# A change to a kernel

A Trainium2 kernel in raw Bass. Each change is traced through the code before it is run; then its result is given, and at the end why.

## The inputs

From the reference program:

~~~python
kernel_name = 'mk_flamingo_gated_d4_seqx_r8_8a6472'
~~~

The reference program's inputs, by name, type and shape:

~~~text
x: float32 [4, 512, 128]
ctx_1024: float32 [4, 77, 128]
mask_BxSxS2_bk0: bool [4, 512, 77]
mask_Bx1x1xS2_bf1: bool [4, 1, 1, 77]
g_xattn: float32 [4]
g_ffn: float32 [4]
L0_xattn_Wq: float32 [128, 128]
L0_xattn_bq: float32 [128]
L0_xattn_Wk: float32 [128, 128]
L0_xattn_bk: float32 [128]
L0_xattn_Wv: float32 [128, 128]
L0_xattn_bv: float32 [128]
L0_xattn_Wo: float32 [128, 128]
L0_xattn_bo: float32 [128]
L0_ffn_router_w: float32 [128, 8]
L0_ffn_router_b: float32 [8]
L0_ffn_expert_w: float32 [8, 128, 128]
L0_ffn_expert_b: float32 [8, 128]
L1_xattn_Wq: float32 [128, 128]
L1_xattn_Wk: float32 [128, 128]
L1_xattn_Wv: float32 [128, 128]
L1_xattn_gq: float32 [128]
L1_xattn_bq: float32 [128]
L1_xattn_gk: float32 [128]
L1_xattn_bk: float32 [128]
L1_xattn_gv: float32 [128]
L1_xattn_bv: float32 [128]
L1_ffn_gate_w: float32 [8, 128]
L1_ffn_wg: float32 [8, 512, 128]
L1_ffn_bg: float32 [8, 512]
L1_ffn_wi: float32 [8, 512, 128]
L1_ffn_bi: float32 [8, 512]
L1_ffn_wo: float32 [8, 128, 512]
L1_ffn_bo: float32 [8, 128]
L2_xattn_Wq: float32 [128, 1024]
L2_xattn_bq: float32 [1024]
L2_xattn_Wk: float32 [128, 1024]
L2_xattn_bk: float32 [1024]
L2_xattn_Wv: float32 [128, 1024]
L2_xattn_bv: float32 [1024]
L2_xattn_Wo: float32 [1024, 128]
L2_xattn_bo: float32 [128]
L2_ffn_g1: float32 [128]
L2_ffn_Wq: float32 [128, 128]
L2_ffn_Wdkv: float32 [128, 64]
L2_ffn_Wuk: float32 [64, 128]
L2_ffn_Wuv: float32 [64, 128]
L2_ffn_Wo: float32 [128, 128]
L2_ffn_g2: float32 [128]
L2_ffn_gate_w: float32 [128, 8]
L2_ffn_w1: float32 [8, 128, 256]
L2_ffn_w2: float32 [8, 256, 128]
L3_xattn_w_q: float32 [128, 128]
L3_xattn_b_q: float32 [128]
L3_xattn_w_k: float32 [128, 128]
L3_xattn_b_k: float32 [128]
L3_xattn_w_v: float32 [128, 128]
L3_xattn_b_v: float32 [128]
L3_xattn_w_o: float32 [128, 128]
L3_xattn_b_o: float32 [128]
L3_ffn_Wp1: float32 [128, 128]
L3_ffn_bp1: float32 [128]
L3_ffn_Wp2: float32 [128, 8]
L3_ffn_bp2: float32 [8]
L3_ffn_W1: float32 [8, 128, 256]
L3_ffn_b1: float32 [8, 256]
L3_ffn_W2: float32 [8, 256, 128]
L3_ffn_b2: float32 [8, 128]
L3_ffn_Wo: float32 [128, 128]
L3_ffn_bo: float32 [128]
~~~

## The kernel

This version passes the check below. Parts that the changes do not touch are left out, as marked.

~~~python
import numpy as np
import concourse.bass as bass
from concourse import mybir
from contextlib import ExitStack
F32 = mybir.dt.float32
BF16 = mybir.dt.bfloat16
F16 = mybir.dt.float16
I32 = mybir.dt.int32
U8 = mybir.dt.uint8
ALU = mybir.AluOpType
ACT = mybir.ActivationFunctionType
AX = mybir.AxisListType
B, S, D = 4, 512, 128
KEYS = 77
H, HD = 16, 8
HD2 = 64
P = 128
TB = S // P
NT = B * TB
HK = H * KEYS
CK = B * KEYS
NC = -(-HK // P)
LAST = HK - (NC - 1) * P
E = 8
HID1 = 512
HID2 = 256
J1, J2 = HID1 // P, HID2 // P
# ... lines 28 to 31 left out
BANK = 512
# ... lines 33 to 39 stand in the diff
TURNED = {X0: 1, F0: 1, X1: 2, F1: 1, X2: 1, MLA: 1, MOE: 1, X3: 1, F3: 1}
def before(table, s, kv):
# ... lines 42 to 48 stand in the diff
KV_SB0 = {X0: 0, X2: 2, X3: 2 + H}
FOLD = {X0: 0, X1: 1, X3: 2}
# ... lines 51 to 57 stand in the diff
        self.k = k
        self.n = k if g is None else g * u + k
        self.group = k // TB if g is None else (g + k // TB if u == TB else None)
    def slot(self, m):
# ... lines 62 to 78 left out
class Chain:
    def __init__(self, eng, sem, base=0):
        self.eng, self.sem, self.base, self.k = eng, sem, base, 0
    def link(self, ins):
        self.k += 1
        ins.then_inc(self.sem, 1)
        self.eng.wait_ge(self.sem, self.base + self.k)
GROUPS = {
# ... lines 87 to 93 stand in the diff
          ("wp1", D), ("bp1", 1), ("wp2", E), ("bp2", E), ("3fwo", D), ("3fbo", D)],
# ... lines 95 to 98 left out
for _g, _items in GROUPS.items():
    _start = _at
    for _n, _w in _items:
        PLACE[_n] = (_at, _w)
# ... lines 103 to 109 stand in the diff
            return ctx.enter_context(nc.sbuf_tensor(name, shape, dt))
        def sem(name):
            return ctx.enter_context(nc.semaphore(name))
        W = sb("W", [P, PACKED])
        def w(name, rows=P):
            a, n = PLACE[name]
            return W[0:rows, a:a + n]
        x = sb("x", [P, NT, D])
        FT = sb("FT", [P, B * S])
# ... lines 119 to 123 left out
        KBD = sb("KBD", [P, B, HK])
        VW = sb("VW", [P, B, NC, D])
        VBD = sb("VBD", [P, HK])
# ... lines 127 to 136 stand in the diff
        tg = sb("tg", [P, 8])
        stats = sb("stats", [P, NT, 6])
# ... lines 139 to 148 left out
        rec = sb("rec", [P, TB])
# ... lines 150 to 156 stand in the diff
        att_flat = att[:, :, :].rearrange("p a n -> p (a n)")
        wT_s = att_flat[0:E, 2 * HK:2 * HK + B * S].rearrange("e (i p) -> e i p", p=P)
        wT_c = PT[0:E, 0, 0:TB, :]
        G = att[:, :, :].rearrange("p a n -> p (a n)")[:, 0:12 * NT * E].rearrange("p (k t e) -> p k t e", k=12, e=E)
        xn_at = (xn_s, PT[:, 1, 4:8, :])
# ... lines 162 to 168 left out
        vT2 = att[:, 2:4, :].rearrange("p a n -> p (a n)").rearrange("p (c n) -> p c n", n=CK)
        VWT = U[:, 4096:4096 + B * HK].rearrange("p (b n) -> p b n", b=B)
# ... lines 171 to 180 stand in the diff
        mneg = C[:, 0:NT * KEYS].rearrange("p (t k) -> p t k", k=KEYS)
# ... lines 182 to 194 left out
        sg = att_flat[:, R0:R0 + 2 * S].rearrange("p (a n) -> p a n", a=2)
# ... lines 196 to 206 stand in the diff
        s_stats, s_aggr, s_ve, s_rstd, s_xn = map(sem, ("stats_done", "aggregated", "var_eps", "rstd_done", "normed"))
        turned, turned_sb = sem("turned"), sem("turned_copied")
        x_new = sem("x_new")
        gate_chain, exp_gate = sem("gate_chain"), sem("exp_gate")
        router_ps = sem("router_ps")
        w_ready, wT_ps, wT_sb, wb_ps = sem("w_ready"), sem("wT_ps"), sem("wT_sb"), sem("wb_ps")
# ... lines 213 to 216 left out
        kbd, vbd, vw_ps, vw_sb, vw_bo = map(sem, ("kbd_done", "vbd_done", "vw_ps", "vw_sb", "vw_bo"))
# ... lines 218 to 226 left out
        v_chain, v_split = sem("v_chain"), sem("v_split")
        mla_ps, v_ps, mla_sb = sem("mla_ps"), sem("v_ps"), sem("mla_sb")
        e0_staged, e0_ps, e0_read, e0_summed = map(sem, ("e0_staged", "e0_ps", "e0_read", "e0_summed"))
        up_ps, silu, gated, down_ps = map(sem, ("up_ps", "silu", "gated", "down_ps"))
# ... lines 231 to 237 stand in the diff
        def tiles_before(s):
# ... lines 239 to 247 left out
        def tok(b, i, n=1):
            return bass.ds(b * TB + i, n)
        def cols(b, n=S):
            return bass.ds(b * n, n)
# ... lines 252 to 270 left out
        def _(sp):
            for sm, n in CREDITS:
                sp.sem_inc(sm, n)
            def load(dst, src, g):
                sp.dma_start(dst, src).then_inc(ld[g], 16)
# ... lines 276 to 278 left out
            for g in "bcde":
                a, z = WIDTH[g]
                load(W[:, a:z], packed[:, a:z], g)
# ... lines 282 to 290 stand in the diff
            sp.wait_ge(x_new, XNEW0[MLA])
            load(U[:, 4096:4096 + E * SEL], w_ffn3, "f3")
            for b in range(B):
                sp.wait_ge(x_new, XNEW0[F3] + b + 1)
# ... lines 295 to 298 left out
        def _(pe):
# ... lines 300 to 306 left out
            def turn(nth, rounds, rows=P, s=None, b=0):
                pe.wait_ge(s_xn, TB * rounds)
                two = s is not None and turn_bank(s, 1) != 7
# ... lines 310 to 317 stand in the diff
                first = B if s == MLA else 0
                ahead = 1 if turn_bank(s, 1) != 7 else 0
                if s in WARM:
                    pe.wait_ge(turned_sb, TURN0[s] + 1)
# ... lines 322 to 337 left out
            def weighted_bias(n, rows):
                pe.wait_ge(w_ready, n + 1)
                for b in range(B):
                    for i in range(TB):
                        t = pe.transpose(ps[0:E, 2 + b, i * P:(i + 1) * P], w_all[:, b * TB + i, :], ident)
                    t.then_inc(wT_ps, 1)
                for b in range(B):
                    pe.wait_ge(wT_sb, n * B + b + 1)
                    for i in range(TB):
                        t = mm(ps[:, 2 + b, i * D:(i + 1) * D], wT_s[:, b * TB + i, :], rows, start=True, stop=True)
                    t.then_inc(wb_ps, 1)
# ... lines 349 to 410 left out
            def cross(s):
# ... lines 412 to 457 left out
                else:
                    pe.wait_ge(vw_sb, FOLD[s] * B + 3)
                if s == X2:
                    pe.wait_ge(bf_done, 3)
# ... lines 462 to 515 stand in the diff
                mm(ps[:, 6, :], w("0wq"), xnT_s[:, :], start=True, stop=True).then_inc(q_ps, 1)
# ... lines 517 to 538 left out
            for b in range(B):
# ... lines 540 to 547 stand in the diff
            pe.wait_ge(ld["d"], 16)
            def latents(b):
                turned_copied(MLA, b)
                mm(ps[:, 6, :], w("mwq"), xnT_s[:, :], start=True, stop=True).then_inc(mla_ps, 1)
# ... lines 552 to 589 left out
            def weigh(t):
                n = t.n
                b, h = batch_and_head(t)
                pe.wait_ge(m_summed, n + 1)
                for c, (i, j) in enumerate(BLOCKS):
                    if c % 4 == 0:
                        pe.wait_ge(m_probsT, n * 3 + c // 4 + 4)
                    for half in range(2):
                        q = mm(ps[:, 7, i * PIECES * VE:(i + 1) * PIECES * VE], PH[:, t.slot(2), half, c, :],
                               values_of(b, j, h), start=(j == 0 and half == 0), stop=(j == i and half == 1))
                q.then_inc(m_attn, 1)
# ... lines 601 to 606 left out
            for b in range(B):
# ... lines 608 to 610 left out
                           start=True, stop=True)
# ... lines 612 to 618 stand in the diff
                if b >= 3:
                    pe.wait_ge(roped, b - 2)
                mm(ps[:, 3 + b % 3, :], w("rot"), FT[:, b * S:(b + 1) * S], start=True, stop=True).then_inc(rot_ps, 1)
# ... lines 622 to 659 left out
        def _(act):
# ... lines 661 to 739 left out
            def gate_exp(n, chain, src, dst):
                act.wait_ge(gate_chain, chain)
                go(dst, src, ACT.Exp).then_inc(exp_gate, 1)
            def copy_wT(n):
                for b in range(B):
# ... lines 745 to 766 stand in the diff
                act.wait_ge(q_ps, b + 1)
                go(FT[:, cols(b)], ps[:, 6, :], ACT.Identity, bias=w("0b")[:, 0:1]).then_inc(q_sb, 1)
# ... lines 769 to 787 left out
            act.wait_ge(turned_sb, TURN0[X1] + 2 * B + 1)
            cross(X1, 1.0)
            starts(act, F1)
# ... lines 791 to 798 stand in the diff
            act.wait_ge(turned_sb, TURN0[X2] + B + 1)
            cross(X2, HD2 ** -0.5)
            starts(act, MLA)
            act.wait_ge(ld["d"], 16)
# ... lines 803 to 834 left out
            for b in range(B):
# ... lines 836 to 838 left out
                go(oT_s[b % 2][:, :], ps[:, b, :], ACT.Copy).then_inc(ot_sb, 1)
            starts(act, MOE)
# ... lines 841 to 847 stand in the diff
                act.wait_ge(q_ps, b + 2 * B + 1)
                go(FT[:, cols(b)], ps[:, 6, :], ACT.Identity, bias=w("3b")[:, 0:1]).then_inc(q_sb, 1)
# ... lines 850 to 864 left out
            def result3(t):
                act.wait_ge(r3_ps, t.n + 1)
                wait(act, o3_ps, t.n)
                go(r_s[:, :, :].rearrange("p i d -> p (i d)"), ps[:, 2, :], ACT.Identity,
                   bias=sel[:, t.slot(2), SEL - 1:SEL]).then_inc(r3_sb, 1)
            skewed_loop(act, [(gelu3, 0), (result3, 1)], B, 2)
        @block.gpsimd
# ... lines 872 to 877 stand in the diff
                at = slice(b * TB, (b + 1) * TB)
                tt(out[:, at], var[:, at], minus_half[:, :], ALU.pow).then_inc(s_rstd, 1)
# ... lines 880 to 908 left out
            pool.wait_ge(ld["m1"], 16)
            pool.tensor_scalar(C[:, 0:NT * KEYS], mask_u8[:, :], 1.0e9, -1.0e9, ALU.mult, ALU.add).then_inc(mneg_set, 1)
            roots(F0)
            values_and_roots(X1)
# ... lines 913 to 918 stand in the diff
            roots(MLA)
# ... lines 920 to 942 left out
        def _(dve):
# ... lines 944 to 961 left out
            def normed(n, n_turn, src, dst, b, rms=None, rows=P):
                dve.wait_ge(s_rstd, n + 1)
                if n_turn is not None:
                    wait(dve, turned, n_turn)
                for i in range(TB):
                    k = b * TB + i
                    if rms is not None:
                        ts(dst(i), src(i), rms[0:rows, k:k + 1], None, ALU.mult).then_inc(s_xn, 1)
                    else:
                        ts(dst(i), src(i), mv[0:rows, k, 0:1], rstd[0:rows, k:k + 1], ALU.subtract, ALU.mult)\
                            .then_inc(s_xn, 1)
            def xn_of(nth, rows=P):
                return lambda i: xn_at[nth % 2][0:rows, i, :]
            def rows_of(t, b):
                return lambda i: t[:, b * TB + i, :]
            def moments_of_x(s, first=0):
                for b in range(first, B):
                    moments(ROUND0[s] + b, rows_of(x, b), b)
# ... lines 980 to 986 stand in the diff
            def row(t, b, i):
                return t[:, tok(b, i), :].rearrange("p t d -> p (t d)")
            def block_keys(s):
                starts(dve, s)
                dst = KBD[:, :, :].rearrange("p b (h k) -> p b h k", k=KEYS)
# ... lines 992 to 1045 left out
                def update(t):
                    dve.wait_ge(attn_out, t.n + n0 + 3)
                    xt = x[:, bass.ds(t.n, 1), :].rearrange("p t d -> p (t d)")
                    stt(xt, ps[:, 6 + t.slot(2), 0:D], tg[:, LAYER[s]:LAYER[s] + 1], xt, ALU.mult, ALU.add)\
                        .then_inc(x_new, 1)
# ... lines 1051 to 1058 left out
            def gate(s, n, base, tanh):
# ... lines 1060 to 1100 left out
                if tanh is not None:
# ... lines 1102 to 1109 stand in the diff
                for b in range(B):
# ... lines 1111 to 1153 stand in the diff
            norm_x(X0)
# ... lines 1155 to 1196 left out
            cross(X1)
# ... lines 1198 to 1205 stand in the diff
            for u in range(1, 3 * H, 2):
# ... lines 1207 to 1267 left out
            for b in range(B):
# ... lines 1269 to 1271 left out
                if b >= 1:
                    dve.wait_ge(x_new, XNEW0[MLA] + b)
                    moments(ROUND0[MOE] + b - 1, rows_of(y, b - 1), b - 1, rms=b + 2)
            starts(dve, MOE)
# ... lines 1276 to 1282 stand in the diff
            dve.wait_ge(ld["rope"], 16)
            dve.wait_ge(kv_ps, KV_PS0[X3] + 3)
# ... lines 1285 to 1355 left out
def _pack(i):
    f = np.float32
    ident = np.eye(P, dtype=f)
# ... lines 1359 to 1365 left out
    v = {
        "ident": ident,
        "hm": (np.arange(P)[:, None] // HD == np.arange(H)[None, :]).astype(f),
        "desc": np.tile(np.arange(E, 0, -1, dtype=f), (P, 1)),
# ... lines 1370 to 1375 left out
        "0eb": _pad(i["L0_ffn_expert_b"]), "0rw": i["L0_ffn_router_w"], "0rb": _rows(i["L0_ffn_router_b"]),
# ... lines 1377 to 1382 stand in the diff
        "mwq": i["L2_ffn_Wq"], "mwd": i["L2_ffn_Wdkv"], "mwuk": _pad(i["L2_ffn_Wuk"]), "mwuv": _pad(i["L2_ffn_Wuv"]),
# ... lines 1384 to 1394 left out
    return np.ascontiguousarray(np.concatenate([v[n] for n in order], 1))
# ... lines 1396 to 1401 left out
def kernel(**inputs):
# ... lines 1403 to 1405 left out
    def up(a):
        return a.transpose(2, 0, 1).reshape(D, -1)
    def down(a):
        e, h, d = a.shape
        return a.reshape(e, h // P, P, d).transpose(2, 0, 1, 3).reshape(P, -1)
    def cols_of(a):
        e, h = a.shape
        return a.reshape(e, h // P, P).transpose(2, 0, 1)
# ... lines 1414 to 1421 stand in the diff
                               2).reshape(P, -1),
# ... lines 1423 to 1427 left out
    nc = _bacc.Bacc("TRN2", target_bir_lowering=False, num_devices=1)
# ... lines 1429 to 1435 stand in the diff
~~~

## The check

Each version is built for the chip and then run in the instruction-level simulator with its race detector on. The run must end, and the outputs must be finite and agree with the reference within bounds. A version can fail by a data race, a semaphore race, a deadlock, NaN or inf, wrong values, a read of memory that it has not written, or a refusal by the build. The simulator fills memory that was never written with NaN and refuses most reads of bytes that still belong to an earlier tile.

## Change 1, to the kernel above

~~~diff
--- before.py
+++ after.py
@@ -33,7 +33,15 @@
 NEG = -3.0e38
 SEL = HID2 + J2 + J2 * D + 1
 TOP1, TOP2, TOP2N = 8, 19, 18
+RANKS = 21
 LN_EPS, RMS_EPS = 1e-5, 1e-6
+K2 = 2
+SLOTS = NT * P * K2 // P + E - 1
+EXPERT = 2 * HID1 + 2 * J1 + HID1
+GATED = 2 * HID1 + 2 * J1
+LOADS = 13
+MAGIC = 8388608.0
+RING = 4
 X0, F0, X1, F1, X2, MLA, MOE, X3, F3 = range(9)
 KV1 = 2
 ROUNDS = {X0: 1, F0: 1, X1: 2, F1: 1, X2: 1, MLA: 2, MOE: 1, X3: 1, F3: 1}
@@ -42,7 +50,7 @@
     return sum(B * table[i] for i in range(s)) + (kv if s > X1 else 0)
 ROUND0 = {s: before(ROUNDS, s, KV1) + (KV1 if s == X1 else 0) for s in range(9)}
 TURN0 = {s: before(TURNED, s, KV1) + (KV1 if s == X1 else 0) for s in range(9)}
-X_NEW = {X0: NT, F0: B + NT, X1: NT, F1: B + NT * E, X2: NT, MLA: B, MOE: NT * E, X3: B + NT, F3: B}
+X_NEW = {X0: NT, F0: B + NT, X1: NT, F1: 2 * B, X2: NT, MLA: B, MOE: NT * E, X3: B + NT, F3: B}
 XNEW0 = {s: 2 + sum(X_NEW[i] for i in range(s)) for s in range(10)}
 LAYER = {X0: 0, X1: 1, X2: 2, X3: 3}
 KV_PS0 = {X0: 0, X1: 2, X2: 3, X3: 3 + H}
@@ -51,7 +59,7 @@
 WARM = {F1: 10, MLA: 18, MOE: 10, F3: 10}
 WARM_FOLD = 4
 EARLY = 3
-UNIT0 = {F1: 0, MOE: B * E * J1}
+UNIT0 = 2
 BLOCKS = [(i, j) for i in range(TB) for j in range(i + 1)]
 class Tile:
     def __init__(self, g, u, k):
@@ -87,7 +95,8 @@
     "a": [("ident", P), ("hm", H), ("desc", E), ("gates", 8), ("ctxT", CK),
           ("0wq", D), ("0wk", D), ("0wv", D), ("0wo", D), ("0b", 3), ("0bo", D)],
     "b": [("0we", E * D), ("0eb", D), ("0rw", E), ("0rb", E),
-          ("1wq", D), ("1wkv", 2 * D), ("1gb", 6), ("1gw", E), ("1bo", D)],
+          ("1wq", D), ("1wkv", 2 * D), ("1gb", 6), ("1gw", E), ("1bo", D), ("below", P), ("lane", P), ("step", NT), ("tile", SLOTS),
+          ("token", NT), ("spare", 1), ("again", E * NT), ("one", 1)],
     "c": [("2wqT", 8 * D), ("2wk", 8 * D), ("2wv", 8 * D), ("2wo", 8 * D), ("2b", 24), ("2bo", D), ("2cm", KEYS)],
     "d": [("mwq", D), ("mwd", LAT), ("mwuk", D), ("mwuv", D), ("mwo", D), ("mg", 2), ("mgw", E), ("mcm", P)],
     "e": [("3wq", D), ("3wk", D), ("3wv", D), ("3wo", D), ("3b", 3), ("3bo", D), ("rot", P),
@@ -103,7 +112,7 @@
         _at += _w
     WIDTH[_g] = (_start, _at)
 PACKED = _at
-def build(nc, x_in, packed, w_ffn1, w_moe, w_ffn3, rope, mask1, mask3, out):
+def build(nc, x_in, packed, w_ffn1, w_moe, w_ffn3, rope, mask1, mask3, normed1, sums1, out):
     ctx = ExitStack()
     with ctx:
         def sb(name, shape, dt=F32):
@@ -127,10 +136,9 @@
         att = sb("att", [P, 4, HK])
         PT = sb("PT", [P, 2, NC, P])
         C = sb("C", [P, B * HK])
-        U = sb("U", [P, 3 * E * HID1])
+        U = sb("U", [P, E * EXPERT])
         mask_u8 = sb("mask_u8", [P, NT * KEYS], U8)
         mask3_u8 = sb("mask3_u8", [P, CK], U8)
-        bo3 = sb("bo3", [P, D])
         identb = sb("identb", [P, P], BF16)
         cmaskb = sb("cmaskb", [P, HK], BF16)
         diagb = sb("diagb", [P, P], BF16)
@@ -150,7 +158,6 @@
         o_sum = sb("o_sum", [P, TB, VE])
         w_all = sb("w_all", [P, NT, E])
         w_c = sb("w_c", [P, TB, E])
-        G3 = sb("G3", [P, 6, B, E])
         hp_s = sb("hp_s", [P, B])
         chosen = sb("chosen", [P, B], I32)
         r_s = PT[:, 0, 0:TB, :]
@@ -171,10 +178,28 @@
         y = U[:, 9100:9100 + NT * D].rearrange("p (t d) -> p t d", d=D)
         cosT = U[:, 11264:11264 + S]
         sinT = U[:, 11264 + S:11264 + 2 * S]
-        WG1 = U[:, 0:E * HID1].rearrange("p (e n) -> p e n", e=E)
-        WI1 = U[:, E * HID1:2 * E * HID1].rearrange("p (e n) -> p e n", e=E)
-        WO1 = U[:, 2 * E * HID1:3 * E * HID1].rearrange("p (e j d) -> p e j d", e=E, d=D)
-        bgi = sb("bgi", [P, 2, E, J1])
+        W1E = U[:, :].rearrange("p (e n) -> p e n", e=E)
+        KBD_flat = KBD[:, :, :].rearrange("p b n -> p (b n)")
+        VW_flat = VW[:, :, :, :].rearrange("p b c n -> p (b c n)")
+        xn1 = KBD_flat[:, 0:NT * D].rearrange("p (t d) -> p t d", d=D)
+        picked = KBD_flat[:, NT * D:NT * D + RING * D].rearrange("p (r d) -> p r d", d=D)
+        pickedT = KBD_flat[:, NT * D + RING * D:NT * D + (RING + 2) * D].rearrange("p (r d) -> p r d", d=D)
+        result = KBD_flat[:, NT * D + (RING + 2) * D:NT * D + (2 * RING + 2) * D].rearrange("p (r d) -> p r d", d=D)
+        lanes = C[:, 0:K2 * NT * P].rearrange("p (n l) -> p n l", l=P)
+        entries = VW_flat[:, 0:K2 * NT * 3 * SLOTS].rearrange("p (n q j) -> p n q j", n=K2 * NT, q=3)
+        back = (KBD_flat[:, 0:NT * D].rearrange("p (t d) -> p t d", d=D),
+                VW_flat[:, 0:NT * D].rearrange("p (t d) -> p t d", d=D))
+        sg1 = FT[:, 0:2 * HID1].rearrange("p (a n) -> p a n", a=2)
+        hh1 = FT[:, 2 * HID1:4 * HID1].rearrange("p (a n) -> p a n", a=2)
+        chosen1 = att[:, :, :].rearrange("p a n -> p (a n)")[:, 12 * NT * E:12 * NT * E + 2 * EXPERT]\
+            .rearrange("p (a n) -> p a n", a=2)
+        zeros = C[:, B * HK - D:B * HK]
+        fits = VBD[:, 0:E * NT].rearrange("p (e t) -> p e t", e=E)
+        ranks = VBD[:, E * NT:2 * E * NT].rearrange("p (e t) -> p e t", e=E)
+        rk = VBD[:, 2 * E * NT:2 * E * NT + 7 * K2 * NT].rearrange("p (k n) -> p k n", k=7)
+        counts = VBD[:, 512:512 + 4 * E].rearrange("p (k e) -> p k e", k=4)
+        plan = VBD[:, 544:544 + 3 * SLOTS].rearrange("p (q j) -> p q j", q=3)
+        src_row, dst_row, owner = (VBD[:, 704 + k * SLOTS:704 + (k + 1) * SLOTS].bitcast(I32) for k in range(3))
         W1M = U[:, 0:E * HID2].rearrange("p (e n) -> p e n", e=E)
         W2M = U[:, E * HID2:2 * E * HID2].rearrange("p (e j d) -> p e j d", e=E, d=D)
         W3F = U[:, 4096:4096 + E * SEL].rearrange("p (e n) -> p e n", e=E)
@@ -196,11 +221,13 @@
         hh = att_flat[:, R0 + 2 * S:R0 + 4 * S].rearrange("p (a n) -> p a n", a=2)
         sel = att[:, 0:2, 0:SEL]
         hh3 = att_flat[:, 2 * HK:2 * HK + 2 * J2 * S].rearrange("p (a f n) -> p a f n", a=2, f=J2)
+        bo3 = att_flat[:, 2 * HK + 2 * J2 * S + 6 * B * E:2 * HK + 2 * J2 * S + 6 * B * E + D]
+        G3 = att_flat[:, 2 * HK + 2 * J2 * S:2 * HK + 2 * J2 * S + 6 * B * E].rearrange("p (k b e) -> p k b e", k=6, e=E)
         wide = PT[:, :, 0:E, :]
         hsum = PT[:, :, E, :]
         ps = ctx.enter_context(nc.psum_tensor("ps", [P, 8, BANK], F32))
         flat = ps[:, :, :].rearrange("p b n -> p (b n)")
-        ld = {g: sem(f"loaded_{g}") for g in list(GROUPS) + ["x", "f1", "bgi", "moe", "f3", "rope", "m1", "m3"]}
+        ld = {g: sem(f"loaded_{g}") for g in list(GROUPS) + ["x", "f1", "moe", "f3", "rope", "m1", "m3", "sums"]}
         consts = sem("consts")
         tanh_done = sem("tanh_done")
         bf_done = sem("bf_done")
@@ -231,7 +258,16 @@
         pol, pol_sb, sel_done, sel_chain = sem("pol"), sem("pol_sb"), sem("sel_done"), sem("sel_chain")
         h3_ps, h3_sb, r3_ps, r3_sb, o3_ps = map(sem, ("h3_ps", "h3_sb", "r3_ps", "r3_sb", "o3_ps"))
         stored, scratch_w = sem("stored"), sem("w_staged")
-        CREDITS = [(turned, 1), (turned_sb, 1), (vw_ps, 2), (vw_sb, 1), (e0_ps, 2), (e0_read, 2), (e0_summed, 2), (gated, 2), (down_ps, 2),
+        zeroed, rank_chain, counted, rank_ps = sem("zeroed"), sem("rank_chain"), sem("counted"), sem("rank_ps")
+        lanes_set, weighed, entered, plan_ps = sem("lanes_set"), sem("weighed"), sem("entered"), sem("plan_ps")
+        planned, owned, xn_out, sum_base = sem("planned"), sem("owned"), sem("xn_out"), sem("sum_base")
+        got = [sem(f"got{r}") for r in range(RING)]
+        got_ps, got_sb = sem("got_ps"), sem("got_sb")
+        gi_set, wo_set = sem("gi_set"), sem("wo_set")
+        gi_ps, silu1, gated1, out_ps, out_sb = sem("gi_ps"), sem("silu1"), sem("gated1"), sem("out_ps"), sem("out_sb")
+        added = [sem(f"added{a}") for a in range(2)]
+        summed = [sem(f"summed{b}") for b in range(B)]
+        CREDITS = [(turned, 1), (turned_sb, 1), (vw_ps, 2), (vw_sb, 1), (e0_ps, 2), (e0_read, 2), (e0_summed, 2), (up_ps, 2), (silu, 2), (down_ps, 4),
                    (m_expd, 4), (m_probsT, 3), (m_normed, 1), (m_summed, 1), (m_scores, 8), (m_probsT_ps, 6), (m_attn, 2),
                    (x_new, 2), (scores, 2), (scores_read, 1), (shifted, 1), (expd, 2), (probs, 2), (probsT_ps, 6),
                    (probsT, 3), (attn_out, 2)]
@@ -282,9 +318,23 @@
                 if g == "b":
                     load(mask_u8[:, :].rearrange("p (t k) -> p t k", k=KEYS),
                          mask1.bitcast(U8).rearrange("(t p k) -> p t k", p=P, k=KEYS), "m1")
-                    load(U[:, :], w_ffn1[:, 0:3 * E * HID1], "f1")
-                    load(bgi[:, :, :, :].rearrange("p a e j -> p (a e j)"), w_ffn1[:, 3 * E * HID1:], "bgi")
+                    load(U[:, :], w_ffn1, "f1")
             load(mask3_u8[:, :], mask3, "m3")
+            sp.wait_ge(zeroed, 1)
+            load(sums1[1].rearrange("(t p) d -> p t d", p=P), zeros[:, :].unsqueeze(1).to_broadcast([P, NT + 1, D]), "sums")
+            load(sums1[0][NT * P:(NT + 1) * P, :], zeros[:, :], "sums")
+            for b in range(B):
+                sp.wait_ge(s_xn, TB * (ROUND0[F1] + b + 1))
+                sp.dma_start(normed1[b * S:(b + 1) * S, :].rearrange("(t p) d -> p t d", p=P),
+                             xn1[:, b * TB:(b + 1) * TB, :]).then_inc(xn_out, 16)
+            sp.wait_ge(x_new, XNEW0[F1] + B)
+            sp.dma_start(sums1[0][0:NT * P, :].rearrange("(t p) d -> p t d", p=P), x[:, :, :]).then_inc(sum_base, 16)
+            for a in range(2):
+                sp.wait_ge(added[a], 16 * len(range(a, SLOTS, 2)))
+            for b in range(B):
+                for a in range(2):
+                    sp.dma_start(back[a][:, b * TB:(b + 1) * TB, :],
+                                 sums1[a][b * S:(b + 1) * S, :].rearrange("(t p) d -> p t d", p=P)).then_inc(summed[b], 16)
             sp.wait_ge(x_new, XNEW0[X2])
             load(U[:, 0:2 * E * HID2], w_moe, "moe")
             load(U[:, 11264:11264 + 2 * S], rope, "rope")
@@ -310,8 +360,8 @@
                 pe.wait_ge(turned_sb, nth if two else nth + 1)
                 bank = 7 if s is None else turn_bank(s, b)
                 for i in range(TB):
-                    t = pe.transpose(ps[:, bank, i * rows:(i + 1) * rows], xn_at[nth % 2][0:rows, i, :],
-                                     ident[0:rows, 0:rows])
+                    src = xn1[:, b * TB + i, :] if s == F1 else xn_at[nth % 2][0:rows, i, :]
+                    t = pe.transpose(ps[:, bank, i * rows:(i + 1) * rows], src, ident[0:rows, 0:rows])
                 t.then_inc(turned, 1)
             def prepare(s, after):
                 starts(pe, s)
@@ -462,54 +512,87 @@
                 if s == X3:
                     pe.wait_ge(nb_set, 1)
                 skewed_loop(pe, [(score, 0), (late_fold, 0), (product, 3), (turn_probs, 2)], NT, TB)
-            def experts(s, J, wg, wi, wo):
-                units = E * J
-                u0 = UNIT0[s]
-                bias = 1 if s == F1 else 0
-                per = E * TB + bias
-                x0 = XNEW0[s]
+            def experts():
+                units = E * J2
+                per = E * TB
+                x0 = XNEW0[MOE]
                 pe.wait_ge(x_new, x0)
                 def chunk(c):
                     def up(u):
-                        e, j = divmod(u, J)
-                        if s == F1:
-                            pe.wait_ge(gated, c * units + u0 + u + 1)
-                        else:
-                            pe.wait_ge(silu, c * units + u0 + u - 1)
-                        t = mm(ps[:, u % 2, :], wg[:, e, j * P:(j + 1) * P], FT[:, cols(c)], start=True, stop=True)
-                        if wi is not None:
-                            t = mm(ps[:, 2 + u % 2, :], wi[:, e, j * P:(j + 1) * P], FT[:, cols(c)],
-                                   start=True, stop=True)
-                        t.then_inc(up_ps, 1)
+                        e, j = divmod(u, J2)
+                        pe.wait_ge(silu, c * units + UNIT0 + u + 1)
+                        mm(ps[:, u % 2, :], W1M[:, e, j * P:(j + 1) * P], FT[:, cols(c)], start=True, stop=True)\
+                            .then_inc(up_ps, 1)
                     def down(u):
-                        e, j = divmod(u, J)
-                        if s == F1:
-                            pe.wait_ge(gated, c * units + u0 + u + 3)
-                        else:
-                            pe.wait_ge(silu, c * units + u0 + u + 1)
+                        e, j = divmod(u, J2)
+                        pe.wait_ge(silu, c * units + UNIT0 + u + 3)
                         if j == 0:
-                            pe.wait_ge(x_new, c * per + (bias if e >= 2 else 0) + (e - 1) * TB + x0)
+                            pe.wait_ge(x_new, c * per + (e - 1) * TB + x0)
                         for i in range(TB):
-                            t = mm(ps[:, 4 + e % 2, i * D:(i + 1) * D], hh[:, u % 2, i * P:(i + 1) * P], wo[:, e, j, :],
-                                   start=(j == 0 and i == 0), stop=(j == J - 1 and i == TB - 1))
+                            t = mm(ps[:, 4 + e % 2, i * D:(i + 1) * D], hh[:, u % 2, i * P:(i + 1) * P], W2M[:, e, j, :],
+                                   start=(j == 0 and i == 0), stop=(j == J2 - 1 and i == TB - 1))
                         t.then_inc(down_ps, 1)
                     up(0)
                     for u in range(1, units):
                         up(u)
-                        if s == F1 and u == 1:
-                            pe.wait_ge(scratch_w, c + 1)
-                            for i in range(TB):
-                                t = pe.transpose(ps[0:E, 6, i * P:(i + 1) * P], w_c[:, i, :], ident)
-                            t.then_inc(wT_ps, 1)
                         down(u - 1)
-                        if s == F1 and u == 2:
-                            pe.wait_ge(wT_sb, c + B + 1)
-                            for i in range(TB):
-                                t = mm(ps[:, 7, i * D:(i + 1) * D], wT_c[:, i, :], w("1bo", E), start=True, stop=True)
-                            t.then_inc(wb_ps, 1)
                     down(units - 1)
                 with pe.Fori(0, B) as c:
                     chunk(c)
+            def dispatch():
+                pe.wait_ge(counted, 1)
+                totals = ranks[:, :, NT - 1]
+                mm(ps[:, 0, 0:E], w("below"), totals, start=True, stop=True)
+                mm(ps[:, 0, E:2 * E], w("one").to_broadcast([P, P]), totals, start=True, stop=True).then_inc(rank_ps, 1)
+                weighted_bias(1, w("1bo", E))
+                for n in range(K2 * NT):
+                    if n == 0:
+                        pe.wait_ge(entered, 1)
+                        pe.wait_ge(weighed, 1)
+                    if n % NT == 0:
+                        pe.wait_ge(lanes_set, n // NT + 1)
+                    t = mm(ps[:, 1, 0:3 * SLOTS], lanes[:, n, :], entries[:, n, :, :].rearrange("p q j -> p (q j)"),
+                           start=(n == 0), stop=(n == K2 * NT - 1))
+                t.then_inc(plan_ps, 1)
+                pe.wait_ge(x_new, XNEW0[F1] + B)
+            def routed():
+                def turn_rows(j):
+                    pe.wait_ge(got[j % RING], 16 * (j // RING + 1))
+                    if j >= 2:
+                        pe.wait_ge(got_sb, j - 1)
+                    if j == 0:
+                        pe.wait_ge(planned, 1)
+                    pe.transpose(ps[:, j % 2, 0:P], picked[:, j % RING, :], ident).then_inc(got_ps, 1)
+                def up(j):
+                    k = j % 2
+                    pe.wait_ge(got_sb, j + 1)
+                    pe.wait_ge(gi_set, j + 1)
+                    if j >= 2:
+                        pe.wait_ge(gated1, (j - 1) * J1)
+                    for a in range(2):
+                        for c in range(J1):
+                            at = a * HID1 + c * P
+                            t = mm(ps[:, 2 + 2 * k + a, c * P:(c + 1) * P], chosen1[:, k, at:at + P], pickedT[:, k, :],
+                                   start=True, stop=True)
+                        t.then_inc(gi_ps, 1)
+                def down(j):
+                    k = j % 2
+                    pe.wait_ge(wo_set, j + 1)
+                    if j >= 2:
+                        pe.wait_ge(out_sb, j - 1)
+                    for c in range(J1):
+                        pe.wait_ge(gated1, j * J1 + c + 1)
+                        at = GATED + c * D
+                        t = mm(ps[:, 6 + k, 0:D], hh1[:, k, c * P:(c + 1) * P], chosen1[:, k, at:at + D],
+                               start=(c == 0), stop=(c == J1 - 1))
+                    t.then_inc(out_ps, 1)
+                for t in range(SLOTS + 2):
+                    if t < SLOTS:
+                        turn_rows(t)
+                    if 0 <= t - 1 < SLOTS:
+                        up(t - 1)
+                    if 0 <= t - 2 < SLOTS:
+                        down(t - 2)
             keys_values(X0)
             def q0(b):
                 turned_copied(X0, b)
@@ -540,8 +623,8 @@
                 turn(TURN0[X1] + B + b, ROUND0[X1] + B + b + 1)
             cross(X1)
             prepare(F1, lambda b: route(F1, b, w("1gw")))
-            pe.wait_ge(ld["f1"], 16)
-            experts(F1, J1, WG1, WI1, WO1)
+            dispatch()
+            routed()
             keys_values(X2)
             prepare(X2, None)
             cross(X2)
@@ -612,7 +695,7 @@
                 t.then_inc(yo_ps, 1)
             prepare(MOE, lambda b: route(MOE, b, w("mgw")))
             pe.wait_ge(ld["moe"], 16)
-            experts(MOE, J2, W1M, None, W2M)
+            experts()
             keys_values(X3)
             def rotate(b):
                 pe.wait_ge(q_sb, b + B + 1)
@@ -745,22 +828,41 @@
                     act.wait_ge(wT_ps, n * B + b + 1)
                     go(wT_s[:, b * TB:(b + 1) * TB, :].rearrange("e i p -> e (i p)"), ps[0:E, 2 + b, :], ACT.Copy)\
                         .then_inc(wT_sb, 1)
-            def hidden(s, J, dst):
-                units = E * J
-                u0 = UNIT0[s]
+            def hidden():
+                units = E * J2
                 with act.Fori(0, B) as c:
                     for u in range(units):
-                        e, j = divmod(u, J)
-                        if s == F1 and u == 2:
-                            act.wait_ge(wT_ps, c + B + 1)
-                            go(wT_c.rearrange("e i p -> e (i p)"), ps[0:E, 6, :], ACT.Copy).then_inc(wT_sb, 1)
-                        act.wait_ge(up_ps, c * units + u0 + u + 1)
-                        if s == F1:
-                            act.wait_ge(gated, c * units + u0 + u + 1)
-                            go(dst[:, u % 2, :], ps[:, u % 2, :], ACT.Silu, bias=bgi[:, 0, e, j:j + 1]).then_inc(silu, 1)
-                        else:
-                            act.wait_ge(down_ps, c * units + u0 + u + 1)
-                            go(dst[:, u % 2, :], ps[:, u % 2, :], ACT.Silu).then_inc(silu, 1)
+                        act.wait_ge(up_ps, c * units + UNIT0 + u + 1)
+                        act.wait_ge(down_ps, c * units + UNIT0 + u + 1)
+                        go(hh[:, u % 2, :], ps[:, u % 2, :], ACT.Silu).then_inc(silu, 1)
+            def routed():
+                def rows(j):
+                    act.wait_ge(got_ps, j + 1)
+                    if j >= 2:
+                        act.wait_ge(gi_ps, 2 * (j - 1))
+                    go(pickedT[:, j % 2, :], ps[:, j % 2, 0:P], ACT.Copy).then_inc(got_sb, 1)
+                def swish(j):
+                    k = j % 2
+                    act.wait_ge(gi_ps, 2 * j + 1)
+                    act.wait_ge(gi_set, j + 1)
+                    for c in range(J1):
+                        if j >= 2:
+                            act.wait_ge(gated1, (j - 2) * J1 + c + 1)
+                        at = 2 * HID1 + c
+                        go(sg1[:, k, c * P:(c + 1) * P], ps[:, 2 + 2 * k, c * P:(c + 1) * P], ACT.Silu,
+                           bias=chosen1[:, k, at:at + 1]).then_inc(silu1, 1)
+                def weigh(j):
+                    act.wait_ge(out_ps, j + 1)
+                    if j >= RING:
+                        act.wait_ge(added[j % 2], 16 * ((j - RING) // 2 + 1))
+                    go(result[:, j % RING, :], ps[:, 6 + j % 2, 0:D], ACT.Copy, scale=plan[:, 2, j:j + 1]).then_inc(out_sb, 1)
+                for t in range(SLOTS + 2):
+                    if t < SLOTS:
+                        rows(t)
+                    if 0 <= t - 1 < SLOTS:
+                        swish(t - 1)
+                    if 0 <= t - 2 < SLOTS:
+                        weigh(t - 2)
             keys_values(X0)
             for b in range(B):
                 turned_copy(X0, b, 0, [(xnT_s[:, :], None, None)])
@@ -791,8 +893,9 @@
             for b in range(B):
                 turned_copy(F1, b, 0, [(FT[:, cols(b)], None, None)])
             gate_exp(1, TOP1 + 12, G[:, 10, :, 0:1], G[:, 11, :, 0:1])
-            act.wait_ge(ld["bgi"], 16)
-            hidden(F1, J1, sg)
+            copy_wT(1)
+            act.wait_ge(planned, 1)
+            routed()
             keys_values(X2)
             for b in range(B):
                 turned_copy(X2, b, 0, [(FT[:, cols(b)], None, None)])
@@ -841,7 +944,7 @@
             for b in range(B):
                 turned_copy(MOE, b, 0, [(FT[:, cols(b)], w("mg")[:, 1:2], None)])
             gate_exp(2, TOP1 + TOP2 + 12, G[:, 10, :, 0:1], G[:, 11, :, 0:1])
-            hidden(MOE, J2, hh)
+            hidden()
             keys_values(X3)
             for b in range(B):
                 turned_copy(X3, b, 0, [(xnT_s[:, :], None, None)])
@@ -872,6 +975,7 @@
         def _(pool):
             tt = pool.tensor_tensor
             pool.memset(minus_half[:, :], -0.5).then_inc(consts, 1)
+            pool.memset(zeros[:, :], 0.0).then_inc(zeroed, 1)
             pool.wait_ge(consts, 1)
             def root(n, b, var=ve, out=rstd):
                 pool.wait_ge(s_ve, n + 1)
@@ -913,6 +1017,30 @@
             roots(X1, 1)
             cross(X1)
             roots(F1)
+            pool.wait_ge(rank_chain, RANKS)
+            tt(entries[:, :, 2, :], entries[:, :, 0, :], rk[:, 5, :].unsqueeze(2).to_broadcast([P, K2 * NT, SLOTS]),
+               ALU.mult).then_inc(weighed, 1)
+            pool.wait_ge(planned, 1)
+            pool.wait_ge(xn_out, 16 * B)
+            def pick(j):
+                if j >= RING:
+                    pool.wait_ge(got_ps, j - RING + 1)
+                pool.indirect_dma_start(picked[:, j % RING, :], None, normed1,
+                                        bass.IndirectOffsetOnAxis(src_row[:, j:j + 1], 0)).then_inc(got[j % RING], 16)
+            def give(j):
+                pool.wait_ge(out_sb, j + 1)
+                if j >= 2:
+                    pool.wait_ge(added[j % 2], 16 * (j // 2))
+                pool.indirect_dma_start(sums1[j % 2], bass.IndirectOffsetOnAxis(dst_row[:, j:j + 1], 0),
+                                        result[:, j % RING, :], None, compute_op=ALU.add).then_inc(added[j % 2], 16)
+            for j in range(RING):
+                pick(j)
+            pool.wait_ge(ld["sums"], 32)
+            pool.wait_ge(sum_base, 16)
+            for j in range(SLOTS):
+                give(j)
+                if j + RING < SLOTS:
+                    pick(j + RING)
             roots(X2)
             cross(X2)
             starts(pool, MLA)
@@ -980,7 +1108,10 @@
             def norm_x(s, first=0):
                 moments_of_x(s, first)
                 for b in range(B):
-                    normed(ROUND0[s] + b, TURN0[s] + b, rows_of(x, b), xn_of(TURN0[s] + b), b)
+                    if s == F1:
+                        normed(ROUND0[s] + b, None, rows_of(x, b), rows_of(xn1, b), b)
+                    else:
+                        normed(ROUND0[s] + b, TURN0[s] + b, rows_of(x, b), xn_of(TURN0[s] + b), b)
             def norm_y(s, n, rms):
                 for b in range(B):
                     normed(n + b, TURN0[s] + b, rows_of(y, b), xn_of(TURN0[s] + b), b, rms=rms)
@@ -1102,8 +1233,8 @@
                     c.link(ts(one(5), one(5), tanh, None, ALU.mult))
                 c.link(tt(one(6), ex, one(5), ALU.mult))
                 c.link(tt(g(7), oh1, wide_(one(5)), ALU.mult))
-                c.link(tt(g(8), g(8), wide_(one(6)), ALU.mult))
-                tt(w_all[:, :, :], g(7), g(8), ALU.add).then_inc(w_ready, 1)
+                c.link(tt(g(9), g(8), wide_(one(6)), ALU.mult))
+                tt(w_all[:, :, :], g(7), g(9), ALU.add).then_inc(w_ready, 1)
                 dve.wait_ge(w_ready, n + 1)
                 assert c.k == (TOP2 if s == F1 else TOP2N), c.k
             def add_weighted_bias(n):
@@ -1111,43 +1242,125 @@
                     dve.wait_ge(wb_ps, n * B + b + 1)
                     xb = x[:, tok(b, 0, TB), :]
                     tt(xb, xb, ps[:, 2 + b, :].rearrange("p (i d) -> p i d", d=D), ALU.add).then_inc(x_new, 1)
-            def experts(s, J, acc):
-                units = E * J
-                u0 = UNIT0[s]
-                bias = 1 if s == F1 else 0
-                per = E * TB + bias
-                x0 = XNEW0[s]
-                w0 = 0 if s == F1 else B
-                dve.wait_ge(w_ready, 3 if s == MOE else 2)
+            def experts():
+                units = E * J2
+                per = E * TB
+                x0 = XNEW0[MOE]
+                dve.wait_ge(w_ready, 3)
                 with dve.Fori(0, B) as c:
                     dve.wait_ge(x_new, c * per + x0)
                     v.tensor_copy(w_c[:, :, :], w_all[:, tok(c, 0, TB), :]).then_inc(scratch_w, 1)
-                    dve.wait_ge(scratch_w, c + w0 + 1)
-                    def gate_unit(u):
-                        e, j = divmod(u, J)
-                        dve.wait_ge(silu, c * units + u0 + u + 1)
-                        dve.wait_ge(down_ps, c * units + u0 + u + 1)
-                        stt(hh[:, u % 2, :], ps[:, 2 + u % 2, :], bgi[:, 1, e, j:j + 1], sg[:, u % 2, :],
-                            ALU.add, ALU.mult).then_inc(gated, 1)
-                    def add_expert(e):
-                        dve.wait_ge(down_ps, c * units + u0 + (e + 1) * J + 2)
-                        if s == F1 and e == 0:
-                            dve.wait_ge(wb_ps, c + B + 1)
-                            xb = x[:, tok(c, 0, TB), :]
-                            tt(xb, xb, ps[:, 7, :].rearrange("p (i d) -> p i d", d=D), ALU.add).then_inc(x_new, 1)
-                        if e + bias >= 1:
-                            dve.wait_ge(x_new, c * per + bias + e * TB + x0)
+                    dve.wait_ge(scratch_w, c + 1)
+                    for e in range(E):
+                        dve.wait_ge(down_ps, c * units + UNIT0 + (e + 1) * J2 + 2)
+                        if e >= 1:
+                            dve.wait_ge(x_new, c * per + e * TB + x0)
                         for i in range(TB):
-                            a = row(acc, c, i)
+                            a = row(y, c, i)
                             stt(a, ps[:, 4 + e % 2, i * D:(i + 1) * D], w_c[:, i, e:e + 1], a, ALU.mult, ALU.add)\
                                 .then_inc(x_new, 1)
-                    for e in range(E):
-                        for j in range(J):
-                            if s == F1:
-                                gate_unit(e * J + j)
-                            if j == 0 and e > 0:
-                                add_expert(e - 1)
-                    add_expert(E - 1)
+            def dispatch():
+                c = Chain(dve, rank_chain)
+                both = G[:, 5:9:3, :, :]
+                c.link(tt(fits[:, :, :], G[:, 5, :, :].rearrange("p t e -> p e t"),
+                          G[:, 8, :, :].rearrange("p t e -> p e t"), ALU.add))
+                flat_of = lambda a: a.rearrange("p e t -> p (e t)")
+                v.tensor_tensor_scan(flat_of(ranks), w("again"), flat_of(fits), 0.0, ALU.mult, ALU.add)\
+                    .then_inc(counted, 1)
+                dve.wait_ge(counted, 1)
+                dve.wait_ge(rank_ps, 1)
+                c.link(tt(fits[:, :, :], ps[:, 0, E:2 * E].unsqueeze(2).to_broadcast([P, E, NT]),
+                          w("step").unsqueeze(1).to_broadcast([P, E, NT]), ALU.is_gt))
+                c.link(v.tensor_reduce(counts[:, 0, :], fits[:, :, :], AX.X, ALU.add))
+                c.link(v.tensor_tensor_scan(counts[:, 1, :], w("one").to_broadcast([P, E]), counts[:, 0, :], 0.0,
+                                            ALU.mult, ALU.add))
+                c.link(tt(counts[:, 2, :], counts[:, 1, :], counts[:, 0, :], ALU.subtract))
+                c.link(stt(counts[:, 3, :], counts[:, 2, :], float(P), ps[:, 0, 0:E], ALU.mult, ALU.add))
+                c.link(stt(fits[:, :, :], ranks[:, :, :], -1.0, counts[:, 3, :].unsqueeze(2).to_broadcast([P, E, NT]),
+                           ALU.add, ALU.add))
+                slot = G[:, 0:2, :, :]
+                c.link(tt(slot, both, fits[:, :, :].rearrange("p e t -> p t e").unsqueeze(1).to_broadcast([P, K2, NT, E]),
+                          ALU.mult))
+                r = lambda k: rk[:, k, :]
+                c.link(v.tensor_reduce(r(0), slot.rearrange("p k t e -> p (k t) e"), AX.X, ALU.add))
+                c.link(ts(r(1), r(0), -(P - 1) / 2, 1.0 / P, ALU.add, ALU.mult))
+                c.link(ts(r(2), r(1), MAGIC, None, ALU.add))
+                c.link(ts(r(1), r(2), MAGIC, float(P), ALU.subtract, ALU.mult))
+                c.link(tt(r(3), r(0), r(1), ALU.subtract))
+                c.link(ts(r(4), r(1), 1.0 / P, None, ALU.mult))
+                w1, w2 = rk[:, 5, 0:NT], rk[:, 5, NT:2 * NT]
+                c.link(v.tensor_copy(w1.unsqueeze(2), G[:, 3, :, 5:6]))
+                c.link(v.tensor_copy(w2.unsqueeze(2), G[:, 3, :, 6:7]))
+                c.link(v.tensor_copy(rk[:, 6, :].rearrange("p (k t) -> p k t", k=K2),
+                                     w("token").unsqueeze(1).to_broadcast([P, K2, NT])))
+                fit = lambda a: a.unsqueeze(1).to_broadcast([P, SLOTS, E])
+                owned_by = C[:, 4096:4096 + SLOTS * E].rearrange("p (j e) -> p j e", e=E)
+                c.link(tt(owned_by, w("tile").unsqueeze(2).to_broadcast([P, SLOTS, E]), fit(counts[:, 1, :]), ALU.is_ge))
+                c.link(v.tensor_reduce(plan[:, 0, :], owned_by, AX.X, ALU.add))
+                c.link(ts(owner[:, :], plan[:, 0, :], float(E - 1), 0.0, ALU.min, ALU.max))
+                wide_n = lambda a: a.unsqueeze(2).to_broadcast([P, K2 * NT, SLOTS])
+                c.link(tt(entries[:, :, 0, :], wide_n(r(4)), w("tile").unsqueeze(1).to_broadcast([P, K2 * NT, SLOTS]),
+                          ALU.is_equal))
+                tt(entries[:, :, 1, :], entries[:, :, 0, :], wide_n(r(6)), ALU.mult).then_inc(entered, 1)
+                for k in range(K2):
+                    at = slice(k * NT, (k + 1) * NT)
+                    tt(lanes[:, at, :], rk[:, 3, at].unsqueeze(2).to_broadcast([P, NT, P]),
+                       w("lane").unsqueeze(1).to_broadcast([P, NT, P]), ALU.is_equal).then_inc(lanes_set, 1)
+                assert c.k == RANKS, c.k
+                add_weighted_bias(1)
+                dve.wait_ge(plan_ps, 1)
+                row_ps = ps[:, 1, 0:3 * SLOTS].rearrange("p (q j) -> p q j", q=3)
+                v.tensor_copy(src_row[:, :], row_ps[:, 1, :])
+                v.tensor_copy(plan[:, 2, :], row_ps[:, 2, :])
+                ts(plan[:, 0, :], row_ps[:, 0, :], -1.0, w("spare"), ALU.add, ALU.mult).then_inc(owned, 1)
+                dve.wait_ge(owned, 1)
+                tt(dst_row[:, :], plan[:, 0, :], row_ps[:, 1, :], ALU.add).then_inc(planned, 1)
+                dve.wait_ge(planned, 1)
+            def routed():
+                held = {}
+                def expert(j):
+                    if j not in held:
+                        _, values = nc.values_load_multi_w_load_instructions(
+                            owner[0:1, j:j + LOADS], engines=[mybir.EngineType.DVE], min_val=0, max_val=E - 1,
+                            skip_runtime_bounds_check_because="owner is clamped to the experts above")
+                        held.clear()
+                        held.update({j + i: a for i, a in enumerate(values)})
+                    return W1E[:, bass.ds(held[j], 1), :].rearrange("p e n -> p (e n)")
+                def take_gi(j):
+                    if j >= 2:
+                        dve.wait_ge(gi_ps, 2 * (j - 1))
+                        dve.wait_ge(silu1, (j - 1) * J1)
+                        dve.wait_ge(gated1, (j - 1) * J1)
+                    v.tensor_copy(chosen1[:, j % 2, 0:GATED], expert(j)[:, 0:GATED]).then_inc(gi_set, 1)
+                def take_wo(j):
+                    if j >= 2:
+                        dve.wait_ge(out_ps, j - 1)
+                    v.tensor_copy(chosen1[:, j % 2, GATED:EXPERT], expert(j)[:, GATED:EXPERT]).then_inc(wo_set, 1)
+                def gate_rows(j):
+                    k = j % 2
+                    dve.wait_ge(gi_ps, 2 * j + 2)
+                    dve.wait_ge(gi_set, j + 1)
+                    if j >= 2:
+                        dve.wait_ge(out_ps, j - 1)
+                    for c in range(J1):
+                        dve.wait_ge(silu1, j * J1 + c + 1)
+                        at = 2 * HID1 + J1 + c
+                        stt(hh1[:, k, c * P:(c + 1) * P], ps[:, 3 + 2 * k, c * P:(c + 1) * P], chosen1[:, k, at:at + 1],
+                            sg1[:, k, c * P:(c + 1) * P], ALU.add, ALU.mult).then_inc(gated1, 1)
+                dve.wait_ge(ld["f1"], 16)
+                take_gi(0)
+                take_wo(0)
+                take_gi(1)
+                for j in range(SLOTS):
+                    if j + 1 < SLOTS:
+                        take_wo(j + 1)
+                    gate_rows(j)
+                    if j + 2 < SLOTS:
+                        take_gi(j + 2)
+                for b in range(B):
+                    dve.wait_ge(summed[b], 32)
+                    at = slice(b * TB, (b + 1) * TB)
+                    tt(x[:, at, :], back[0][:, at, :], back[1][:, at, :], ALU.add).then_inc(x_new, 1)
             dve.wait_ge(ld["a"], 16)
             v.tensor_copy(identb[:, :], w("ident")).then_inc(bf_done, 1)
             dve.wait_ge(ld["x"], 16)
@@ -1198,8 +1411,8 @@
             starts(dve, F1)
             norm_x(F1, EARLY)
             gate(F1, 1, TOP1, tg[:, 5:6])
-            dve.wait_ge(ld["bgi"], 16)
-            experts(F1, J1, x)
+            dispatch()
+            routed()
             starts(dve, X2)
             moments_of_x(X2)
             dve.wait_ge(ld["c"], 16)
@@ -1276,7 +1489,7 @@
             moments(ROUND0[MOE] + B - 1, rows_of(y, B - 1), B - 1, rms=B + 2)
             norm_y(MOE, ROUND0[MOE], rstd)
             gate(MOE, 2, TOP1 + TOP2, None)
-            experts(MOE, J2, y)
+            experts()
             starts(dve, X3)
             dve.wait_ge(ld["e"], 16)
             dve.wait_ge(ld["m3"], 16)
@@ -1377,6 +1590,14 @@
         "1wq": i["L1_xattn_Wq"], "1wkv": np.concatenate([i["L1_xattn_Wk"], i["L1_xattn_Wv"]], 1),
         "1gb": np.stack([i["L1_xattn_" + k] for k in ("gq", "bq", "gk", "bk", "gv", "bv")], 1),
         "1gw": i["L1_ffn_gate_w"].T, "1bo": _pad(i["L1_ffn_bo"]),
+        "below": np.triu(np.ones((P, P), f), 1),
+        "lane": np.tile(np.arange(P, dtype=f), (P, 1)),
+        "step": np.tile(np.arange(NT, dtype=f) * P, (P, 1)),
+        "tile": np.tile(np.arange(SLOTS, dtype=f), (P, 1)),
+        "token": np.arange(NT, dtype=f)[None, :] * P + np.arange(P, dtype=f)[:, None],
+        "spare": -(NT * P + np.arange(P, dtype=f))[:, None],
+        "again": np.tile((np.arange(E * NT) % NT > 0).astype(f), (P, 1)),
+        "one": np.ones((P, 1), f),
         "2wqT": two(i["L2_xattn_Wq"].T), "2wk": i["L2_xattn_Wk"], "2wv": i["L2_xattn_Wv"], "2wo": two(i["L2_xattn_Wo"]),
         "2b": np.concatenate([_columns(i["L2_xattn_" + k]) for k in ("bq", "bk", "bv")], 1),
         "2bo": _rows(i["L2_xattn_bo"], KEYS), "2cm": causal,
@@ -1414,8 +1635,9 @@
     arrays = {
         "x": i["x"].reshape(B * S, D),
         "packed": _pack(i),
-        "ffn1": np.concatenate([up(i["L1_ffn_wg"]), up(i["L1_ffn_wi"]), down(i["L1_ffn_wo"].transpose(0, 2, 1)),
-                                cols_of(i["L1_ffn_bg"]).reshape(P, -1), cols_of(i["L1_ffn_bi"]).reshape(P, -1)], 1),
+        "ffn1": np.concatenate([up(i["L1_ffn_wg"]).reshape(P, E, HID1), up(i["L1_ffn_wi"]).reshape(P, E, HID1),
+                                cols_of(i["L1_ffn_bg"]), cols_of(i["L1_ffn_bi"]),
+                                down(i["L1_ffn_wo"].transpose(0, 2, 1)).reshape(P, E, HID1)], 2).reshape(P, -1),
         "moe": np.concatenate([i["L2_ffn_w1"].transpose(1, 0, 2).reshape(D, -1), down(i["L2_ffn_w2"])], 1),
         "ffn3": np.concatenate([i["L3_ffn_W1"].transpose(1, 0, 2), cols_of(i["L3_ffn_b1"]),
                                 down(i["L3_ffn_W2"]).reshape(P, E, J2 * D), i["L3_ffn_b2"].T[:, :, None]],
@@ -1429,7 +1651,9 @@
     args = {k: nc.dram_tensor(k, a.shape, mybir.dt.from_np(a.dtype), kind="ExternalInput").ap()
             for k, a in arrays.items()}
     out = nc.dram_tensor("out_x", (B * S, D), F32, kind="ExternalOutput").ap()
+    normed1 = nc.dram_tensor("normed1", (NT * P, D), F32, kind="Internal").ap()
+    sums1 = [nc.dram_tensor(f"sums1_{a}", ((NT + 1) * P, D), F32, kind="Internal").ap() for a in range(2)]
     build(nc, args["in_x"], args["in_packed"], args["in_ffn1"], args["in_moe"], args["in_ffn3"], args["in_rope"],
-          args["in_mask1"], args["in_mask3"], out)
+          args["in_mask1"], args["in_mask3"], normed1, sums1, out)
     r = _run(nc, [arrays], core_ids=[0])
     return r.results[0]["out_x"].reshape(B, S, D)
~~~

### Trace

1. Hunks in order.
   - Constants: SLOTS = 16·128·2/128+7 = 39, EXPERT = 1544, `X_NEW[F1]` = 8, `UNIT0 = 2`.
   - Pack group "b" gains eight tables. U grows; `bo3`, `G3` and `bgi` leave their own tensors.
   - New views go on KBD, VW, C, FT, att and VBD.
   - New semaphores; CREDITS changes gated 2 to up_ps 2 and silu 2, and down_ps from 2 to 4.
   - SP stores DRAM `normed1` and `sums1` and reloads `sums1`.
   - PE, ACT, Pool and DVE replace F1's dense experts by `dispatch` and `routed`.
   - `experts()` and `hidden()` now serve MOE only.
   - Host packing and Internal DRAM tensors.

2. Space. U gains 64 floats and group "b" gains 128+128+16+39+16+1+128+1 = 457. The removed tensors give back 128+192+64 = 384. Net growth is 137 floats, 548 bytes.

3. Do the views fit?
   - KBD holds 4928 floats; xn1, picked, pickedT and result end at 3328.
   - VW holds 5120; entries need 32·3·39 = 3744.
   - C: lanes end at 4096, `owned_by` at 4408, zeros start at 4800.
   - VBD: ends at 821 of 1232.
   - att: chosen1 occupies 1536..4624 of 4928. It overlaps `wT_s`, but DVE writes it only after `add_weighted_bias(1)` has waited on every `wb_ps`.

   All fit. Earlier uses of C's last columns are in omitted lines.

4. Does RANKS match? Links: fits, is_gt, reduce, scan, subtract, stt, stt (7); slot, reduce, four steps r1, r2, r1, r3, then r4 (14); w1, w2, token, owned_by, reduce, owner, entries (21). The assert holds. Pool's weighing waits for 21 and therefore sees `entries[:, :, 0, :]`.

5. Can dispatch hang? PE waits `counted`, posts `rank_ps`, and runs `weighted_bias(1)`, for which ACT calls `copy_wT(1)`. It then waits `entered`, `weighed` and both `lanes_set`, none of which needs PE beyond `rank_ps`. DVE waits wb_ps, then plan_ps. PE's final wait is met by `add_weighted_bias`, four increments. No cycle. Bank 0 takes two start matmuls on disjoint columns. The Trainium skill says first_mm clears bits and not data, so the first result survives.

6. Ring trips of `routed`.
   - j=0: got[0] ≥ 16 and planned ≥ 1.
   - j=4: pick waits got_ps ≥ 1, and weigh waits added[0] ≥ 16, which is give(0).
   - j=38: give waits added[0] ≥ 304, the 19 earlier even gives.
   - `take_gi(13)` reloads `held` at loop trip 11, after `take_wo(12)` of that same trip, so no old key is needed later. 39 owners are three loads of 13.
   - SP waits added ≥ 320 and ≥ 304 before loading `back`.
   - Accumulating DMAs into one `sums1` buffer are serialized by `added`, as the skill's DMA page requires. Spare rows 2048+p are distinct by partition.

   The ring closes.

7. Does the rounding behave? `ts(r(2), r(1), MAGIC, None, ALU.add)` with MAGIC = 2^23. For rank 0, r1 = -63.5/128 = -0.496. Below 2^23 the fp32 spacing is 0.5, so 8388607.504 becomes 8388607.5. Then r1 becomes -64 and r4 becomes -0.5, which equals no tile index. Ranks 0 to 31 have r1 < -0.25 and take this path; rank 32 gives -0.246 and rounds to 0. So 32 routed rows of the first tile lose their contribution. That is a value fault, if the run reaches its outputs.

8. MOE's counters. Before the change, the printed code for MOE had PE `up(u)` wait silu ≥ c·16 + 128 + u - 1. F1 had supplied B·E·J1 = 128 increments and silu had no credit. Hence unit u waited for unit u-2, with nothing to spare. `down(u)` waited for 128 + u + 1.

9. After the change F1 increments `silu1`, `gated1` and `gi_ps`, not `silu`. The bases at MOE are therefore the credits: up_ps 2, silu 2, down_ps 4. Could an omitted line add to silu? The old MOE wait on `down`, which needs unit u finished, would have been too loose with another increment before it. The old base of 128 matches F1 alone.

10. Trip c=0, u=0 by hand.
    - PE: `pe.wait_ge(silu, c * units + UNIT0 + u + 1)` needs 0+2+0+1 = 3. silu stands at 2.
    - ACT: `act.wait_ge(up_ps, ... UNIT0 + u + 1)` needs up_ps ≥ 3. up_ps stands at 2, and only `up(0)` raises it.
    - ACT's second wait, down_ps ≥ 3, is already met by 4.
    - ACT would post silu = 3 only after up_ps = 3.

    PE waits for ACT's first Silu and ACT waits for PE's first up matmul: a cycle.

11. Is it merely one count off and otherwise reachable? Even past `up(0)`, `down(0)` needs silu ≥ 5, which means three Silu results when at most `up(0)` and `up(1)` have been issued. These formulas presuppose a base of 4 on silu, as down_ps has; the CREDITS line gives `(silu, 2)` once, and its other printed lines have no silu entry. DVE's add of expert 0 needs down_ps ≥ 2+2+2 = 6, i.e. two downs over 4, which never come. Everything after MOE (X3, F3) stalls too, and SP waits for x_new counts past MLA that never arrive.

12. Weighing. The rounding of step 7 would alter values, but outputs are written only after F3, which is never reached. The PE/ACT cycle of step 10 holds on every schedule, since both engines execute their waits in program order and no other printed line raises either semaphore. The forecast is that the run stops at MOE's first unit with PE waiting on silu and ACT waiting on up_ps.

Verdict before the run: it deadlocks (chance of passing: 3 in 100).

### Result

The version deadlocked.

~~~text
DeadlockException: Deadlock detected!
simulate(): machine quiescent with 5 timeline(s) still parked — deadlock:
  Core 0: PE waits for ACT, ACT waits for PE.
  The program has branches, so an instruction said to be still to come may never run.
  Core 0: PE is stuck at I-11048 (FusedRegOps, just before kernel.py:524): silu (Sem188) is 2 and must be >= 3. ACT I-6317 (Activation, kernel.py:837) would add 1, but comes 2 instructions after I-6316, where ACT is stuck; 15 more instructions would add to it.
  Core 0: ACT is stuck at I-6316 (EventSemaphore, just before kernel.py:837): up_ps (Sem187) is 2 and must be >= 3. PE I-3728 (Matmult, kernel.py:524) would add 1, but comes 1 instruction after I-11048, where PE is stuck; 15 more instructions would add to it.
  Core 0: PL is stuck at I-7281 (EventSemaphore, just before kernel.py:989): x_new (Sem123) is 82 and must be >= 210. DVE I-10396 (TensorScalarPtr, kernel.py:1260) would add 1, but comes 1 instruction after I-11263, where DVE is stuck; 47 more instructions would add to it.
  Core 0: SP is stuck at I-116 (DMACopy, kernel.py:345): x_new (Sem123) is 82 and must be >= 231. DVE I-10396 (TensorScalarPtr, kernel.py:1260) would add 1, but comes 1 instruction after I-11263, where DVE is stuck; 47 more instructions would add to it.
  Core 0: DVE is stuck at I-11263 (FusedRegOps, just before kernel.py:1260): down_ps (Sem190) is 4 and must be >= 6. PE I-3744 (Matmult, kernel.py:532) would add 1, but comes 9 instructions after I-11048, where PE is stuck; 15 more instructions would add to it.
~~~

## Trying a fix

Steps 10 and 11 found it: PE's `silu` is 2 and needs 3, ACT's `up_ps` is 2 and needs 3, because the waits presuppose four credits. `(silu, 4)` corrects both PE formulas at once. Step 7's rounding, unreached by the message, needs `MAGIC` of 1.5 times 2^23.

~~~diff
--- before.py
+++ after.py
@@ -41,5 +41,5 @@
 GATED = 2 * HID1 + 2 * J1
 LOADS = 13
-MAGIC = 8388608.0
+MAGIC = 12582912.0
 RING = 4
 X0, F0, X1, F1, X2, MLA, MOE, X3, F3 = range(9)
@@ -268,5 +268,5 @@
         added = [sem(f"added{a}") for a in range(2)]
         summed = [sem(f"summed{b}") for b in range(B)]
-        CREDITS = [(turned, 1), (turned_sb, 1), (vw_ps, 2), (vw_sb, 1), (e0_ps, 2), (e0_read, 2), (e0_summed, 2), (up_ps, 2), (silu, 2), (down_ps, 4),
+        CREDITS = [(turned, 1), (turned_sb, 1), (vw_ps, 2), (vw_sb, 1), (e0_ps, 2), (e0_read, 2), (e0_summed, 2), (up_ps, 2), (silu, 4), (down_ps, 4),
                    (m_expd, 4), (m_probsT, 3), (m_normed, 1), (m_summed, 1), (m_scores, 8), (m_probsT_ps, 6), (m_attn, 2),
                    (x_new, 2), (scores, 2), (scores_read, 1), (shifted, 1), (expd, 2), (probs, 2), (probsT_ps, 6),
~~~

With four credits `up(0)` and `up(1)` start, `up(2)` needs 5, so unit 0's Silu, and `down(0)` needs 5 as well. ACT's and DVE's counts already fit 2 and 4. The new `MAGIC` has spacing 1 on both sides, so ranks 0 to 31 reach tile 0. Remaining risk lies after MOE, which has not run: `bo3` and `G3` now share `att`, and their use is left out. A pass is likely. Chance of passing: 82 in 100.

The patched version passed the check.

The run confirms that MOE's PE/ACT cycle is gone and that X3 and F3 finish within bounds; the patched version was not run on a chip. Four `silu` credits cure the fault without added order: `up(2)` and `down(0)` both need 5, which is unit 0's Silu. The other place to mend is PE's two offsets, each lowered by 2. The `MAGIC` hunk was not tested alone. The risk before this run did not lie only after MOE: the deadlock had come before any output was compared, so the values of F1's routed experts were unchecked as well.

## Why change 1 failed

The rule comes from the code's own counts: base and offset of a wait together must equal the credits and earlier increments on its semaphore plus the increments of this loop that the wait needs. The base alone may leave the credits out, if the offset counts them. Before the change, F1's `gated` had two credits, base 0 and offsets +1 and +3, while MOE's `silu` had F1's 128 increments as base and offsets -1 and +1. The first offsets already count two credits, and the second base counts all that came before. The change joined the first offsets to a base of the second kind, `UNIT0 = 2`, so the two credits were counted twice.

The rounding has its own rule. A constant added to round to whole numbers must keep the sum where fp32 spacing is 1, also for negative inputs. 1.5 times 2^23 does so; 2^23 does not.

A chip would hang too: the debugging page of the Trainium skill lists unsatisfiable semaphore waits as a cause of hangs.

The trace in hindsight. The forecast was right. Step 10 decided it, with the same values as the message.

Step 11's inference holds: +1 and +3 fit a `silu` base of 4. The patched version supplies exactly that and passes.

Step 9 leaned on left-out lines for the absence of other `silu` increments; the reported value 2 settles that. Step 3 left earlier uses of C's last columns open; the deadlock did not settle it, but the patched version passed with the race detector on.

Step 7's rounding fault is sound by recount: ranks 0 to 31 give r1 from -0.496 to -0.254, which land on -0.5. Its effect on the outputs was never seen, since the deadlock came first and the patched version no longer has the fault.

To carry over. When a change replaces one producer's increments by start-up credits, recompute each wait on that semaphore for the first unit and the first slot reuse, checking whether the new base constant already includes the credit before keeping an offset from another semaphore.
